# One transformer layer: self-attention, latent cross-attention and top-8 expert FFN

A Trainium2 kernel in raw Bass, and a series of changes to it. Each change is traced through the code, then its result is given.

The 2048 tokens run as four blocks of 512, each made of four tiles that hold two 64-token sequences. Every compute engine has its own program: `linear(0)` and `pairs(0, ...)`, then `cross(b)` and `pairs(b + 1)` in a `Fori` loop with a peeled end, then the expert FFN. In `pairs` the tensor engine makes queries for eight head pairs, VectorE and GpSimd rotate them into `roped`, `latent_q` writes latent queries to two PSUM banks, and ScalarE copies them to `lq`. In `cross`, `scores` writes banks 0 and 1, softmax runs in `e`, `turn` and `context` bring the result to `ct`, and `project` multiplies `ct` with the folded output weights `u_w`. Counting semaphores such as `s_rope`, `s_qr`, `s_lq` and `s_sc`, with thresholds that grow with `b`, order the engines.

## The inputs

The reference program's inputs, by name, type and shape:

~~~text
x: float32 [32, 64, 256]
ctx_512: float32 [32, 64, 64]
L0_attn_Wq: float32 [256, 256]
L0_attn_Wk: float32 [256, 256]
L0_attn_Wv: float32 [256, 256]
L0_attn_Wg: float32 [256, 256]
L0_attn_Wp: float32 [256, 256]
L0_xattn_Wq: float32 [2048, 256]
L0_xattn_w_kc_q: float32 [16, 128, 192]
L0_xattn_w_kc_kv: float32 [16, 128, 64]
L0_xattn_W_qr: float32 [16, 192, 64]
L0_xattn_W_kr: float32 [16, 64, 64]
L0_xattn_Wo: float32 [256, 2048]
L0_ffn_gate_weight: float32 [32, 256]
L0_ffn_gate_up_proj: float32 [32, 192, 256]
L0_ffn_down_proj: float32 [32, 256, 96]
L0_ffn_layer_alpha: float32 []
~~~

## The kernel

This version passes the check below. Parts that the changes do not touch are left out, as marked.

~~~python
from contextlib import ExitStack
import numpy as np
import concourse.bass as bass
from concourse import mybir
F32 = mybir.dt.float32
F32R = mybir.dt.float32r
I32 = mybir.dt.int32
ALU = mybir.AluOpType
ACT = mybir.ActivationFunctionType
AX = mybir.AxisListType.X
P = 128
D = 256
KC = D // P
SEQ = 64
TOKENS = 32 * SEQ
TILES = 4
BT = TILES * P
BLOCKS = TOKENS // BT
SEQS = BT // SEQ
PAIRS = 8
DC = 64
DQ = 192
HALF = DQ // 2
EXPERTS = 32
INTER = 96
TOPK = 8
TAU = 0.05
GROUP = 4
ROWS = GROUP * INTER // P
SHARE = INTER // ROWS
GROUPS = EXPERTS // GROUP
GW = GROUP * INTER
LN_EPS = 1e-5
RMS_EPS = float(np.finfo(np.float32).eps)
RSQRT_SEED = 1597463007.0
def build(nc, a, out, c_dram):
    ctx = ExitStack()
    sb = lambda stack, name, shape, dt=F32: stack.enter_context(nc.sbuf_tensor(name, shape, dt))
    sem = lambda name: ctx.enter_context(nc.semaphore(name))
# ... lines 40 to 120 left out
    GU = KC * 2 * GW
    def gate_up(w, kc, gu, j):
        o = (kc * 2 + gu) * GW + j * P
        return w[:, o:o + P]
    def down(w, j, m):
        o = GU + j * D + m * P
        return w[:, o:o + P]
    ps = ctx.enter_context(nc.psum_tensor("ps", [P, 8, 512], F32))
    bank = lambda i: ps[:, i, :]
    KV_BANKS = (3, 5)
    LOGITS = ps[:, 5, 0:TILES * EXPERTS]
    m_bank = lambda g, h: 4 + (g + h) % 2
    q_bank = lambda p, h: (6 if p < PAIRS - 1 else 2, 7)[h]
    LAST_LOGITS = ps[:, 4, 0:TILES * EXPERTS]
# ... lines 135 to 181 left out
    class Own:
        def __init__(self, eng, s):
            self.eng, self.s, self.n = eng, s, 0
        def step(self, ins):
            ins.then_inc(self.s, 1)
            self.n += 1
            return self.n
        def need(self, n=None):
            self.eng.wait_ge(self.s, self.n if n is None else n)
        def restart(self):
            self.need()
            self.eng.sem_clear(self.s)
            self.n = 0
    def split_matmuls(pe, dst, l_hi, l_lo, r_hi, r_lo, first, last, check=False):
        pe.matmul(dst, l_hi, r_hi, start=first, stop=False, skip_group_check=check)
        pe.matmul(dst, l_hi, r_lo, start=False, stop=False, skip_group_check=check)
# ... lines 198 to 211 left out
    STEPS = 2 * BLOCKS * ROWS
    NB = 2 * BLOCKS
    def place(k):
        return k // (BLOCKS * ROWS) % 2, k // ROWS % BLOCKS, k % ROWS
    cols = lambda n: slice(n * BT, (n + 1) * BT)
    def over_groups(eng, body):
        body(0, True, False)
        with eng.Fori(0, GROUPS // 2 - 2) as i:
            body(i + 1, False, False)
        body(GROUPS // 2 - 1, False, True)
    C_BANKS = (6, 7, 5, 4)
# ... lines 223 to 231 left out
    def cT_out(act, n):
        act.wait_ge(s_q, 24 * BLOCKS)
        act.wait_ge(s_ctp, n + 1)
        act.activation(cT[0:EXPERTS, cols(n)], ps[0:EXPERTS, C_BANKS[n], :], ACT.Copy).then_inc(s_cT, 1)
    def y_hi_out(act, n):
        src = x2T[:] if n == LAST else x2T_all[:, :, cols(n)]
        if n == LAST:
            act.wait_ge(s_x2T, 4 * BLOCKS)
        else:
            act.wait_ge(s_q, 24 * BLOCKS)
            act.wait_ge(s_kept, 32 * LAST + 1)
        act.activation(y_hi[:, :, cols(n)], src, ACT.Copy).then_inc(s_yhi, 1)
    def y_lo_out(pool, n):
        src = x2T[:] if n == LAST else x2T_all[:, :, cols(n)]
        pool.wait_ge(s_yhi, n + 1)
        pool.tensor_tensor(y_lo[:, :, cols(n)], src, y_hi[:, :, cols(n)].bitcast(F32), ALU.subtract).then_inc(s_ylo, 1)
    def f_hi_out(act, w, part):
        s = slice(part * 768, (part + 1) * 768)
        act.activation(f_hi[:, w, s], f_raw[:, w, s], ACT.Copy).then_inc(s_fhi, 1)
    def f_lo_out(pool, w, g):
        pool.wait_ge(s_fhi, g * 3 + 3)
        pool.tensor_tensor(f_lo[:, w], f_raw[:, w], f_hi[:, w].bitcast(F32), ALU.subtract).then_inc(s_flo, 1)
    F_PARTS = 6
    F_LO_STEPS = (5, 15)
    def f_lo_part(dve, w, g, part):
# ... lines 257 to 259 left out
        if part == F_PARTS - 1:
            ins.then_inc(s_flo, 1)
    def h_lo_out(eng, done, k, used=True):
        eng.wait_ge(s_hhi, done + 1)
        if used:
            eng.wait_ge(s_d, done - 2)
        if eng is nc.gpsimd and k == POOL_STEP:
            eng.wait_ge(s_hlo, done)
        eng.tensor_tensor(h_lo[:, k % 3], hc[:, k % 2], h_hi[:, k % 3].bitcast(F32), ALU.subtract).then_inc(s_hlo, 1)
    TURN_C = 7
    X2_STEP, LOGITS_STEP, ROUTE_STEPS = 0, 1, (1, 2, 3, 4, 5, 6)
    FINAL_BANKS = (4, 4, 0, 2)
    POOL_STEP = 17
    FINAL_STEP = 18
    def final_sum(n):
        f = FINAL_BANKS[n]
        return ps[:, f:f + 2, :].rearrange("p k (t d) -> p (k t) d", d=D)
    def ffn_scalar(act, x2T_out):
        def body(it, first, last):
            base = it * STEPS
            def hi(k):
                act.wait_ge(s_hc, base + k + 1)
                if not first or k >= 3:
                    act.wait_ge(s_d, base + k - 2)
                act.activation(h_hi[:, k % 3], hc[:, k % 2], ACT.Copy).then_inc(s_hhi, 1)
            for k in range(STEPS):
                act.wait_ge(s_g, base + k + 1)
# ... lines 287 to 323 left out
        over_groups(act, body)
    def ffn_pool(pool):
        y_lo_out(pool, LAST)
        for k in range(POOL_STEP, STEPS):
            h_lo_out(pool, (GROUPS // 2 - 1) * STEPS + k, k)
    def ffn_sync(sp, keep_x2):
        def load(w, g):
            sp.dma_start(f_raw[:, w, 0:GU], a["L0_ffn_gate_up_proj"][g]).then_inc(s_fload[w], 16)
            sp.dma_start(f_raw[:, w, GU:], a["L0_ffn_down_proj"][g]).then_inc(s_fload[w], 16)
        def load_c(w, g, n):
            rows = c_dram[g, :, cols(n)].unsqueeze(1).broadcast_to((GROUP, SHARE, BT))
            sp.dma_start(cb[:, w, cols(n)], rows).then_inc(s_cb[w][n], 16)
        def store_c(n):
            sp.wait_ge(s_cT, n + 1)
            sp.dma_start(c_dram.rearrange("g e t -> (g e) t")[:, cols(n)], cT[0:EXPERTS, cols(n)]).then_inc(s_cdram, 16)
            sp.wait_ge(s_cdram, 16 * n + 16)
            load_c(0, 0, n)
            load_c(1, 1, n)
        sp.wait_ge(s_qr, PAIRS * BLOCKS)
        sp.wait_ge(s_q, 24 * BLOCKS)
        sp.wait_ge(s_kept, 32 * LAST + 1)
        load(0, 0)
        load(1, 1)
        for n in range(LAST):
            store_c(n)
        keep_x2(LAST)
        store_c(LAST)
        with sp.Fori(0, GROUPS // 2 - 1) as it:
            for w in range(2):
                sp.wait_ge(s_flo, 2 * it + w + 1)
                load(w, 2 * it + w + 2)
            for w in range(2):
                for n in range(BLOCKS):
                    sp.wait_ge(s_hc, it * STEPS + w * (STEPS // 2) + ROWS * (n + 1))
                    load_c(w, 2 * it + w + 2, n)
        for n in range(BLOCKS):
            sp.wait_ge(s_res, TILES * (n + 1) - 2 * (n == LAST))
            if n == LAST:
                sp.wait_ge(s_res_end, 2)
            sp.dma_start(out[n], res[:, n]).then_inc(s_out, 16)
        sp.wait_ge(s_out, 16 * BLOCKS)
    def ffn_vector(dve, own, shift_logits, route):
# ... lines 366 to 383 left out
        def body(it, first, last):
            base = it * STEPS
            def lo(k):
                h_lo_out(dve, base + k, k, not first or k >= 3)
            def accumulate(nb):
# ... lines 389 to 392 left out
                dve.wait_ge(s_acc, it * NB + nb + 1)
                dve.tensor_tensor(acc[:, :, cols(n)], acc[:, :, cols(n)], ps[:, 6:8, :], ALU.add).then_inc(s_acc, 1)
            for k in range(STEPS):
                if (k - 5) % ROWS == 0 and (not first or k >= 5):
# ... lines 397 to 433 left out
    def ffn_tensor(pe, turn_x2, logits):
        def body(it, first, last):
            base = it * STEPS
            def up(k):
# ... lines 438 to 444 left out
                if first and k == 0:
                    pe.wait_ge(s_sub, 8 * BLOCKS)
                if first and k == 1:
                    pe.wait_ge(s_at, 4 * BLOCKS)
# ... lines 449 to 467 left out
            def turn_out(n):
# ... lines 469 to 474 left out
                for t in range(TILES):
                    for m in range(KC):
                        c = n * BT + t * P
                        mm = pe.transpose(ps[:, f + t // 2, (t % 2) * D + m * P:(t % 2) * D + (m + 1) * P],
                                          acc[:, m, c:c + P], ident[:])
                mm.then_inc(s_ft, 1)
# ... lines 481 to 493 left out
                if last and k == FINAL_STEP:
                    turn_out(0)
                if last and k == FINAL_STEP + 3:
                    turn_out(1)
            if last:
                dn(STEPS - 2)
                turn_out(2)
                dn(STEPS - 1)
                turn_out(3)
        over_groups(pe, body)
    block = ctx.enter_context(nc.Block())
    LAST = BLOCKS - 1
    def over_blocks(eng, linear, pairs, cross):
        linear(0)
        pairs(0, False, True)
        with eng.Fori(0, LAST - 1) as b:
            cross(b, True)
            pairs(b + 1, True, True)
        cross(LAST - 1, True)
        pairs(LAST, True, False)
        cross(LAST, False)
    @block.sync
    def _(sp):
        def load_x(b):
            sp.dma_start(xb[:], a["x"][b]).then_inc(s_xb, 16)
        def load_kv(b):
            for h in range(2):
                sp.dma_start(kv[64 * h:64 * h + 64, :, :], a["ctx_512"][b]).then_inc(s_kv, 16)
        load_x(0)
        sp.dma_start(ident[:], a["ident"]).then_inc(s_ident, 16)
        for i, name in enumerate(("L0_attn_Wq", "L0_attn_Wk", "L0_attn_Wv", "L0_attn_Wg")):
            sp.dma_start(raw_w[i], a[name]).then_inc(s_raw0[i], 16)
        sp.dma_start(x2f[:, 0:2048], a["L0_xattn_W_qr"]).then_inc(s_raw2, 16)
        sp.dma_start(x2f[:, 2048:2560], a["L0_xattn_W_kr"]).then_inc(s_raw2, 16)
        for dst, name in ((mask[:], "mask"), (ropek[:], "ropek"), (wp[:], "L0_attn_Wp")):
            sp.dma_start(dst, a[name]).then_inc(s_const, 16)
        load_kv(0)
        sp.dma_start(raw_kcq, a["L0_xattn_w_kc_q"]).then_inc(s_raw1, 16)
        sp.dma_start(raw_wq, a["L0_xattn_Wq"]).then_inc(s_raw1, 16)
        sp.wait_ge(s_wlo, 4)
        sp.dma_start(raw_kv, a["L0_xattn_w_kc_kv"]).then_inc(s_raw3, 16)
        for dst, name in ((ropeq[:], "ropeq"), (rev_index[:], "rev_index"), (gate_w[:], "L0_ffn_gate_weight")):
            sp.dma_start(dst, a[name]).then_inc(s_tables, 16)
        sp.dma_start(alpha[:], a["L0_ffn_layer_alpha"].broadcast_to((P, 1))).then_inc(s_tables, 16)
        sp.wait_ge(s_mps, PAIRS // 2)
        sp.dma_start(raw_wo, a["L0_xattn_Wo"]).then_inc(s_raw3, 16)
        def keep_x2(b):
            sp.wait_ge(s_x2T, 4 * b + 4)
            sp.dma_start(x2T_all[:, :, bass.ts(b, BT)], x2T[:]).then_inc(s_kept, 16)
        def keep_c(b):
            sp.wait_ge(s_c, b + 1)
            sp.dma_start(c_all[:, bass.ts(b, TILES), :], rt[:, 3, :, :]).then_inc(s_kept, 16)
        def next_kv(b):
            sp.wait_ge(s_bd, 2 * b + 2)
            load_kv(b + 1)
        def next_x(b):
            sp.wait_ge(s_r1, 2 * b + 2)
            load_x(b + 1)
        next_x(0)
        with sp.Fori(0, LAST - 1) as b:
            next_kv(b)
            keep_x2(b)
            next_x(b + 1)
            keep_c(b)
        next_kv(LAST - 1)
        keep_x2(LAST - 1)
        keep_c(LAST - 1)
        ffn_sync(sp, keep_x2)
    @block.gpsimd
    def _(pool):
        pool.memset(bd[:, :, :], 0.0).then_inc(s_zero, 1)
        pool.wait_ge(s_const, 3 * 16)
        pool.wait_ge(s_zero, 1)
        cosk = ropek[:, 0, :].unsqueeze(1).broadcast_to((P, SEQS, DC))
        def rope_kv(b):
            pool.wait_ge(s_kv, 32 * b + 32)
            for lo, src in ((0, 32), (32, 0)):
                sink = ropek[:, 1, lo:lo + 32].unsqueeze(1).broadcast_to((P, SEQS, 32))
                pool.tensor_tensor(kt[:, :, lo:lo + 32], kv[:, :, src:src + 32], sink, ALU.mult).then_inc(s_kprod, 1)
            pool.wait_ge(s_kprod, 3 * b + 2)
            pool.tensor_tensor(kv[:], kv[:], cosk, ALU.mult).then_inc(s_kprod, 1)
        def diagonal(b):
            pool.wait_ge(s_kprod, 3 * b + 3)
            for h in range(2):
                r = slice(64 * h, 64 * h + 64)
                if h:
                    pool.wait_ge(s_bd, 2 * b + 1)
                pool.tensor_tensor(bd[r, :, 64 * h:64 * h + 64], kv[r], kt[r], ALU.add).then_inc(s_bd, 1)
            pool.wait_ge(s_bd, 2 * b + 2)
        def linear(b):
            rope_kv(b)
            diagonal(b)
        def pairs(b, later, following):
            if later:
                pool.wait_ge(s_uo, 4 * b)
            for p in range(PAIRS):
                for k in range(2):
                    pool.wait_ge(s_rp, 24 * b + 3 * p + k + 1)
                    if p >= 2 and k == 0:
                        pool.wait_ge(s_qr, 8 * b + p - 1)
                    pool.tensor_tensor(roped[:, p % 2, k], prod[:, 2 * k], prod[:, 2 * k + 1], ALU.add)\
                        .then_inc(s_rope, 1)
        def cross(b, following):
            if following:
                rope_kv(b + 1)
                pool.wait_ge(s_seqfree, b + 1)
                diagonal(b + 1)
            else:
                for n in range(LAST):
                    y_lo_out(pool, n)
                    if n == 0:
                        f_lo_out(pool, 0, 0)
        over_blocks(pool, linear, pairs, cross)
        ffn_pool(pool)
    @block.scalar
    def _(act):
        def squares(b):
            act.wait_ge(s_xb, 16 * b + 16)
            for t in range(TILES):
                act.activation(xn[:, t], xb[:, t], ACT.Square, accum_out=ss[:, t:t + 1]).then_inc(s_ss, 1)
        def xT_hi_out(b, m, s_in, s_done):
            act.wait_ge(s_in, 2 * b + m + 1)
            act.activation(xT_hi[:, m], bank((6, 7)[m]), ACT.Copy).then_inc(s_done, 1)
        def tanh(b, i):
            act.wait_ge(s_pj, 8 * b + i + 1)
            act.activation(qkgv[:, (0, 1, 2, 3, 6, 7, 4, 5)[i]], bank(6 + i % 2), ACT.Tanh, scale=0.5).then_inc(s_th, 1)
        def x2T_out(b, t, f):
            act.wait_ge(s_x2t, 4 * b + t + 1)
            if t == 0:
                act.wait_ge(s_kept, 32 * b + 1)
            act.activation(x2T[:, :, t * P:(t + 1) * P],
                           ps[:, f, 0:KC * P].rearrange("p (c s) -> p c s", c=KC), ACT.Copy).then_inc(s_x2T, 1)
        def bdT_out(b, i):
            act.wait_ge(s_bdt, 2 * b + i + 1)
            act.activation(bdT[:, 4 * i:4 * i + 4, :].rearrange("p s n -> p (s n)"), bank(KV_BANKS[i]), ACT.Copy)\
                .then_inc(s_bdT, 1)
        def a_hi_out(k):
            p, kc = k // KC, k % KC
            act.wait_ge(s_aps, k + 1)
            act.activation(a_hi[:, kc, p, :], ps[:, k % 4, 0:384], ACT.Copy).then_inc(s_ahi, 1)
        def linear(b):
            squares(b)
            def w_hi_out(i):
                act.wait_ge(s_raw0[i], 16)
                act.activation(w_hi[:, i], raw_w[i], ACT.Copy).then_inc(s_whi, 1)
            w_hi_out(0)
            xT_hi_out(b, 0, s_xt, s_xthi)
            xT_hi_out(b, 1, s_xt, s_xthi)
            for i in range(1, 4):
                w_hi_out(i)
            tanh(b, 0)
            tanh(b, 1)
            for g in range(PAIRS // 2):
                act.wait_ge(s_mps, g + 1)
                for h in range(2):
                    act.activation(m_w[64 * h:64 * h + 64, 2 * g:2 * g + 2, :],
                                   ps[64 * h:64 * h + 64, m_bank(g, h), :].rearrange("p (r n) -> p r n", r=2),
                                   ACT.Copy).then_inc(s_m, 1)
            for i in range(2, 6):
                tanh(b, i)
            for k in range(4):
                a_hi_out(k)
            tanh(b, 6)
            tanh(b, 7)
            for k in range(4, 16):
                a_hi_out(k)
            for i in range(PAIRS // 2):
                act.wait_ge(s_ups, i + 1)
                act.activation(u_w[:, 2 * i:2 * i + 2, :], bank(4 + i % 2).rearrange("p (r d) -> p r d", d=D), ACT.Copy)\
                    .then_inc(s_u, 1)
            xT_hi_out(b, 0, s_x1t, s_x1hi)
            xT_hi_out(b, 1, s_x1t, s_x1hi)
            bdT_out(b, 0)
            bdT_out(b, 1)
        def pairs(b, later, following):
            act.wait_ge(s_x1, 4 * b + 4)
            if later:
                x2T_out(b - 1, 2, 5)
            else:
                act.activation(x1[:], xn[:], ACT.Copy).then_inc(s_x1c, 1)
            for p in range(PAIRS):
                act.wait_ge(s_qr, 8 * b + p + 1)
                for h in range(2):
                    for th in range(2):
                        r = 64 * (h ^ th)
                        ins = act.activation(lq[64 * h:64 * h + 64, p, 256 * th:256 * th + 256],
                                             ps[r:r + 64, q_bank(p, h), 0:256], ACT.Copy)
                ins.then_inc(s_lq, 1)
                if later and p == 0:
                    x2T_out(b - 1, 3, 2)
                    act.activation(x1[:], xn[:], ACT.Copy).then_inc(s_x1c, 1)
                if later and p == 2:
                    act.wait_ge(s_lsub, b)
                    act.activation(rt[:, 1], rt[:, 0], ACT.Exp).then_inc(s_lexp, 1)
                if following and p == 1:
                    act.wait_ge(s_x1c, b + 1)
                    squares(b + 1)
        def cross(b, following):
            n = b + 1
            def expo(t):
                for i in range(2):
                    w = e[:, t % 2, i * 512:(i + 1) * 512]
                    act.wait_ge(s_sub, 8 * b + 2 * t + i + 1)
                    act.activation(w, w, ACT.Exp).then_inc(s_exp, 1)
            def turned(t):
                act.wait_ge(s_tp, 4 * b + t + 1)
                act.activation(at[:, t % 2], ps[:, 2:4, :].rearrange("p k (r s) -> p (k r) s", s=P), ACT.Copy)\
                    .then_inc(s_at, 1)
            def context(t):
                for h in range(2):
                    act.wait_ge(s_av, 8 * b + 2 * t + h + 1)
                    act.activation(ct[:, :, 64 * h:64 * h + 64], bank(4 + h).rearrange("p (r s) -> p r s", s=SEQ),
                                   ACT.Copy).then_inc(s_ct, 1)
            xout = lambda t: x2T_out(b, t, 5 if following else 7)
            if following:
                xT_hi_out(n, 0, s_xt, s_xthi)
# ... lines 710 to 735 left out
                bdT_out(n, 1)
            else:
                for m in range(LAST):
                    cT_out(act, m)
# ... lines 740 to 748 left out
                f_hi_out(act, 0, 0)
                turned(2)
                expo(3)
                context(2)
                f_hi_out(act, 0, 1)
                turned(3)
                f_hi_out(act, 0, 2)
                xout(0)
                context(3)
                xout(1)
                y_hi_out(act, 1)
                y_hi_out(act, 2)
        over_blocks(act, linear, pairs, cross)
        ffn_scalar(act, x2T_out)
    @block.vector
    def _(dve):
        own = Own(dve, s_own_v)
        bc = lambda x, n: x.unsqueeze(2).broadcast_to((P, x.shape[1], n))
        def norm_rows(src, t0, n, s_done):
            for t in range(t0, t0 + n):
                own.step(dve.bn_stats(stats[:, t, :], src[:, t]))
            own.need()
            for t in range(t0, t0 + n):
                own.step(dve.bn_aggr(mv[:, t, :], stats[:, t, :]))
            own.need()
            val, y, w = (nt[:, k, t0:t0 + n] for k in range(3))
            own.step(dve.tensor_scalar(val, mv[:, t0:t0 + n, 1], LN_EPS, None, ALU.add))
            if n == 1:
                own.step(dve.tensor_scalar(half, mv[:, t0:t0 + n, 1], LN_EPS, -0.5, ALU.add, ALU.mult))
            rsqrt(dve, own, val, y, w, half if n == 1 else None)
            own.need()
            for t in range(t0, t0 + n):
# ... lines 781 to 790 left out
        def xT_lo_out(b, m, s_in, s_done):
            dve.wait_ge(s_in, 2 * b + m + 1)
            dve.tensor_tensor(xT_lo[:, m], bank(6 + m), xT_hi[:, m].bitcast(F32), ALU.subtract).then_inc(s_done, 1)
# ... lines 794 to 815 left out
        def a_lo_out(k):
            p, kc = k // KC, k % KC
            dve.wait_ge(s_ahi, k + 1)
            dve.tensor_tensor(a_lo[:, kc, p, :], ps[:, k % 4, 0:384], a_hi[:, kc, p, :].bitcast(F32), ALU.subtract)\
                .then_inc(s_alo, 1)
        def linear(b):
            rms(b)
            def w_lo_out(i):
                dve.wait_ge(s_whi, i + 1)
                dve.tensor_tensor(w_lo[:, i], raw_w[i], w_hi[:, i].bitcast(F32), ALU.subtract).then_inc(s_wlo, 1)
            w_lo_out(0)
            xT_lo_out(b, 0, s_xthi, s_xtlo)
            xT_lo_out(b, 1, s_xthi, s_xtlo)
            for i in range(1, 4):
                w_lo_out(i)
            for i in range(6):
                silu(b, i)
            for k in range(8):
                a_lo_out(k)
            dve.wait_ge(s_const, 3 * 16)
            masked(b)
            for k in range(8, 12):
                a_lo_out(k)
            gated(b, 0)
            gated(b, 1)
            for k in range(12, 16):
                a_lo_out(k)
            residual1(b, 0)
            residual1(b, 1)
            norm1(b)
            xT_lo_out(b, 0, s_x1hi, s_x1lo)
            xT_lo_out(b, 1, s_x1hi, s_x1lo)
            dve.wait_ge(s_tables, 4 * 16)
            own.step(dve.tensor_scalar(neg, alpha[:], 0.0, None, ALU.is_lt))
            own.restart()
        t64 = lambda ap: ap.rearrange("p (s n) -> p s n", n=SEQ)
        def times(dst, src, table):
            return dve.tensor_tensor(
                t64(dst), t64(bank(src)), ropeq[:, table, :].unsqueeze(1).broadcast_to((P, SEQS, SEQ)), ALU.mult)
        def pairs(b, later, following):
            own.need()
            for p in range(PAIRS):
                if following and p == 6:
                    rms(b + 1)
                f = 3 * (p % 2)
                for k in range(3):
                    if k < 2:
                        if p >= 1:
                            dve.wait_ge(s_rope, 16 * b + 2 * p - 1 + k)
                        dve.wait_ge(s_q, 24 * b + 3 * p + 2)
                        times(prod[:, 2 * k], f + k, 2 * k)
                        times(prod[:, 2 * k + 1], f + 1 - k, 2 * k + 1).then_inc(s_rp, 1)
                    else:
                        if p >= 2:
                            dve.wait_ge(s_qr, 8 * b + p - 1)
                        dve.wait_ge(s_q, 24 * b + 3 * p + 3)
                        times(roped[:, p % 2, 2], f + 2, 4)
                        times(roped[:, p % 2, 3], f + 2, 5).then_inc(s_rp, 1)
                if later and p == 0:
                    norm2(b - 1, 3)
                if later and p == 2:
                    shift_logits(b - 1, LOGITS)
                if later and 3 <= p < 6:
                    route(b - 1, 2 * p - 6)
                    route(b - 1, 2 * p - 5)
            own.restart()
        heads = lambda ap: ap.rearrange("p (h l) -> p h l", l=SEQ)
        def shift(b, t):
# ... lines 884 to 887 left out
            for i in range(2):
                dve.wait_ge(s_sc, 8 * b + 2 * t + i + 1)
                sc = heads(bank(i))
                m = mx[:, t % 2, 8 * i:8 * i + 8]
# ... lines 892 to 894 left out
                dve.tensor_tensor(heads(e[:, t % 2, i * 512:(i + 1) * 512]), sc, bc(m, SEQ), ALU.subtract)\
                    .then_inc(s_sub, 1)
        def normalise(b, t, halves=(0, 1)):
            for i in halves:
# ... lines 899 to 906 left out
        def residual2(b, t, f):
            dve.wait_ge(s_uo, 4 * b + t + 1)
            if t == 0:
                dve.wait_ge(s_x1c, b + 1)
            dve.tensor_tensor(x1[:, t], ps[:, f, 0:D], x1[:, t], ALU.add).then_inc(s_r2, 1)
        def norm2(b, t):
            dve.wait_ge(s_r2, 4 * b + t + 1)
            own.need()
            norm_rows(x1, t, 1, s_x2)
# ... lines 916 to 918 left out
        def tt(o, x, y, op):
            own.need()
            own.step(dve.tensor_tensor(o, x, y, op))
# ... lines 922 to 930 left out
        def route(b, part):
# ... lines 932 to 974 left out
            else:
# ... lines 976 to 982 left out
                dve.tensor_tensor(r3, r2, rb(2), ALU.mult).then_inc(s_c, 1)
        def cross(b, following):
            n = b + 1
            if following:
                xT_lo_out(n, 0, s_xthi, s_xtlo)
                xT_lo_out(n, 1, s_xthi, s_xtlo)
                shift(b, 0)
                normalise(b, 0)
                silu(n, 0)
                shift(b, 1)
                silu(n, 1)
                silu(n, 2)
                normalise(b, 1)
                silu(n, 3)
                shift(b, 2)
                silu(n, 4)
                residual2(b, 0, 4)
                normalise(b, 2)
                silu(n, 5)
                norm2(b, 0)
                shift(b, 3)
                residual2(b, 1, 4)
                normalise(b, 3, (0,))
                masked(n)
                normalise(b, 3, (1,))
                gated(n, 0)
                gated(n, 1)
                norm2(b, 1)
                residual1(n, 0)
                residual2(b, 2, 4)
                residual1(n, 1)
                norm1(n)
                xT_lo_out(n, 0, s_x1hi, s_x1lo)
                xT_lo_out(n, 1, s_x1hi, s_x1lo)
                residual2(b, 3, 4)
                norm2(b, 2)
            else:
                shift(b, 0)
                normalise(b, 0)
                shift(b, 1)
                normalise(b, 1)
                shift(b, 2)
                residual2(b, 0, 6)
                normalise(b, 2)
                shift(b, 3)
                residual2(b, 1, 6)
                normalise(b, 3)
                norm2(b, 0)
                norm2(b, 1)
                residual2(b, 2, 6)
                norm2(b, 2)
                residual2(b, 3, 6)
                norm2(b, 3)
        over_blocks(dve, linear, pairs, cross)
        ffn_vector(dve, own, shift_logits, route)
    @block.tensor
    def _(pe):
        def turn_x(b, m, s_in, s_done):
            for t in range(TILES):
                pe.wait_ge(s_in, 4 * b + t + 1)
                mm = pe.transpose(ps[:, 6 + m, t * P:(t + 1) * P], xn[:, t, m * P:(m + 1) * P], ident[:])
            mm.then_inc(s_done, 1)
        def projection(b, i):
            w, m = (0, 1, 2, 3)[i // 2], i % 2
            if i == 0:
                pe.wait_ge(s_xtlo, 2 * b + 2)
            if i >= 2:
                pe.wait_ge(s_pa, 6 * b + i - 1)
            if w == 2:
                for t in (2 * m, 2 * m + 1):
                    s = slice(t * P, (t + 1) * P)
                    for kc in range(KC):
                        mm = split_matmuls(pe, ps[:, 6 + m, (t % 2) * D:(t % 2 + 1) * D], xT_hi[:, kc, s],
                                           xT_lo[:, kc, s], w_hi[:, w, kc, :], w_lo[:, w, kc, :],
                                           kc == 0, kc == KC - 1)
            else:
                s = slice(m * P, (m + 1) * P)
                for kc in range(KC):
                    mm = split_matmuls(pe, bank(6 + m), w_hi[:, w, kc, s], w_lo[:, w, kc, s], xT_hi[:, kc, :],
# ... lines 1062 to 1091 left out
        def fold_m():
            pe.wait_ge(s_raw2, 2 * 16)
            for g in range(PAIRS // 2):
                if g >= 2:
                    pe.wait_ge(s_m, 2 * g - 2)
                for p in (2 * g, 2 * g + 1):
                    for k in range(4):
                        for h in range(2):
                            r = slice(64 * h, 64 * h + 64)
                            o = (p % 2 * 4 + k) * DC
                            mm = pe.matmul(ps[r, m_bank(g, h), o:o + DC], l_qr[r, p, k, :], r_kr[r, p, :],
                                           start=True, stop=True)
                mm.then_inc(s_mps, 1)
        def fold_a(k0, k1):
            pe.wait_ge(s_raw1, 32)
            for k in range(k0, k1):
                p, kc = k // KC, k % KC
                if k >= 4:
                    pe.wait_ge(s_alo, k - 3)
                o = ps[:, k % 4, 0:384]
                l = [raw_wq[:, 2 * p + h, kc * P:(kc + 1) * P] for h in range(2)]
                for h in range(2):
                    mm = pe.matmul(o.rearrange("p (k n) -> p k n", k=3)[:, :, 64 * h:64 * h + 64], l[h],
                                   raw_kcq[:, 2 * p + h, :].rearrange("p (k n) -> p k n", k=3),
                                   start=True, stop=True)
                mm.then_inc(s_aps, 1)
        def fold_u():
            pe.wait_ge(s_raw3, 32)
            pe.wait_ge(s_m, PAIRS)
            for i in range(PAIRS // 2):
                if i >= 2:
                    pe.wait_ge(s_u, i - 1)
                for p in (2 * i, 2 * i + 1):
                    for h in range(2):
                        mm = pe.matmul(ps[64 * h:64 * h + 64, 4 + i % 2, (p % 2) * D:(p % 2 + 1) * D],
                                       raw_kv[:, 2 * p + h, :], raw_wo[:, 2 * p + h, :], start=True, stop=True)
                mm.then_inc(s_ups, 1)
        def turn_x2(b, t, f):
            pe.wait_ge(s_x2, 4 * b + t + 1)
            for m in range(KC):
                mm = pe.transpose(ps[:, f, m * P:(m + 1) * P], x1[:, t, m * P:(m + 1) * P], ident[:])
            mm.then_inc(s_x2t, 1)
        def logits(b, place):
            pe.wait_ge(s_x2T, 4 * b + 4)
            for t in range(TILES):
                for kc in range(KC):
                    mm = pe.matmul(place[:, t * EXPERTS:(t + 1) * EXPERTS], x2T[:, kc, t * P:(t + 1) * P],
                                   gate_w[:, kc, :], start=kc == 0, stop=kc == KC - 1)
            mm.then_inc(s_lg, 1)
        def linear(b):
            pe.wait_ge(s_ident, 16)
            turn_x(b, 0, s_xn, s_xt)
            turn_x(b, 1, s_xn, s_xt)
            pe.wait_ge(s_wlo, 1)
            projection(b, 0)
            projection(b, 1)
            fold_m()
            pe.wait_ge(s_wlo, 4)
            for i in range(2, 6):
                projection(b, i)
            fold_a(0, 4)
            projection(b, 6)
            projection(b, 7)
            fold_a(4, 8)
            self_scores(b)
            fold_a(8, 12)
            self_context(b, 0)
            self_context(b, 1)
            fold_a(12, 16)
            pe.wait_ge(s_const, 3 * 16)
            attn_out(b, 0)
            attn_out(b, 1)
            fold_u()
            turn_x(b, 0, s_x1, s_x1t)
            turn_x(b, 1, s_x1, s_x1t)
            pe.wait_ge(s_u, PAIRS // 2)
            pe.wait_ge(s_alo, PAIRS * KC)
            turn_kv(b, 0, KV_BANKS[0])
            turn_kv(b, 1, KV_BANKS[1])
            pe.wait_ge(s_tables, 4 * 16)
            pe.sem_inc(s_kept, 1)
        def pairs(b, later, following):
            def latent_q(p):
                if p == 0:
                    pe.wait_ge(s_bdT, 2 * b + 2)
                if p >= 1:
                    pe.wait_ge(s_lq, 8 * b + p)
                for k in range(4):
                    if k < 2:
                        pe.wait_ge(s_rope, 16 * b + 2 * p + k + 1)
                    elif k == 2:
                        pe.wait_ge(s_rp, 24 * b + 3 * p + 3)
                    if k < 3:
                        pe.nop(nofuse=True)
                    for h in range(2):
                        for th in range(2):
                            i = slice(64 * h, 64 * h + 64)
                            r = 64 * (h ^ th)
                            mm = pe.matmul(ps[r:r + 64, q_bank(p, h), 0:256], m_w[i, p, k * DC:(k + 1) * DC],
                                           roped[i, p % 2, k, 256 * th:256 * th + 256], start=k == 0, stop=k == 3)
                mm.then_inc(s_qr, 1)
            pe.wait_ge(s_x1lo, 2 * b + 2)
            for p in range(PAIRS):
                if p == 1:
                    pe.wait_ge(s_bdT, 2 * b + 2)
                if later and p == 1:
                    turn_x2(b - 1, 2, 5)
                    pe.wait_ge(s_r2, 4 * b)
                    pe.wait_ge(s_ct, 8 * b)
                if p >= 2:
                    pe.wait_ge(s_rp, 24 * b + 3 * p - 3)
                if later and p == 2:
                    turn_x2(b - 1, 3, 2)
                if later and p == 3:
                    logits(b - 1, LOGITS)
                for k in range(3):
                    if later and k == 2 and p in (1, 2):
                        pe.wait_ge(s_x2T, 4 * b - 2 + p)
                    if later and k == 2 and p == 3:
                        pe.wait_ge(s_lsub, b)
                    s = slice(k * P, (k + 1) * P)
                    for kc in range(KC):
                        mm = split_matmuls(pe, bank(3 * (p % 2) + k), a_hi[:, kc, p, s], a_lo[:, kc, p, s],
                                           xT_hi[:, kc, :], xT_lo[:, kc, :], kc == 0, kc == KC - 1)
                    mm.then_inc(s_q, 1)
                if p >= 1:
                    latent_q(p - 1)
            latent_q(PAIRS - 1)
        def cross(b, following):
            n = b + 1
            def scores(t):
                pe.wait_ge(s_rp, 24 * b + 24)
                for p in range(PAIRS):
                    if t >= 1 and p % 4 == 0:
                        pe.wait_ge(s_sub, 8 * b + 2 * t - 1 + p // 4)
                    if t == 0:
                        pe.wait_ge(s_lq, 8 * b + p + 1)
                    for h in range(2):
                        mm = pe.matmul(ps[64 * h:64 * h + 64, p // 4, (p % 4) * P:(p % 4 + 1) * P],
                                       lq[:, p, t * P + 64 * h:t * P + 64 * h + 64], bdT[:, 2 * t + h, :],
                                       start=True, stop=True)
                    if p % 4 == 3:
                        mm.then_inc(s_sc, 1)
            def turn(t):
                for p in range(PAIRS):
                    if p % 4 == 0:
                        pe.wait_ge(s_nrm, 8 * b + 2 * t + p // 4 + 1)
                    mm = pe.transpose(ps[:, 2 + p // 4, (p % 4) * P:(p % 4 + 1) * P], e[:, t % 2, p * P:(p + 1) * P],
                                      ident[:])
                mm.then_inc(s_tp, 1)
            def context(t):
                pe.wait_ge(s_at, 4 * b + t + 1)
                if following and t >= 1:
                    pe.wait_ge(s_r2, 4 * b + t)
                if not following and t == 0:
                    pe.wait_ge(s_cT, LAST)
                for h in range(2):
                    if following and t == 3 and h == 1:
                        pe.wait_ge(s_x2T, 4 * b + 2)
                    if not following and t >= 1:
                        pe.wait_ge(s_ct, 8 * b + 2 * t)
                    pe.matmul(bank(4 + h), bd[:, 2 * t + h, :], at[:, t % 2, :, 64 * h:64 * h + 64],
                              start=True, stop=True).then_inc(s_av, 1)
            def project(t):
                f = 4 if following else 6
                pe.wait_ge(s_ct, 8 * b + 2 * t + 2)
                if not following and t >= 1:
                    pe.wait_ge(s_r2, 4 * b + t)
                for p in range(PAIRS):
                    mm = pe.matmul(ps[:, f, 0:D], ct[:, p, :], u_w[:, p, :], start=p == 0, stop=p == PAIRS - 1)
                mm.then_inc(s_uo, 1)
            def xout(t):
                if following:
                    pe.wait_ge(s_ct, 8 * b + 6)
                if t >= 1:
                    pe.wait_ge(s_x2T, 4 * b + t)
                turn_x2(b, t, 5 if following else 7)
            if following:
                pe.wait_ge(s_lq, 8 * b + 7)
                turn_x(n, 0, s_xn, s_xt)
                pe.wait_ge(s_lq, 8 * b + 8)
                turn_x(n, 1, s_xn, s_xt)
                scores(0)
# ... lines 1275 to 1310 left out
                turn_kv(n, 1, KV_BANKS[1])
            else:
                pe.wait_ge(s_lq, 8 * b + 7)
                turn_c(pe, 0)
                pe.wait_ge(s_lq, 8 * b + 8)
                turn_c(pe, 1)
                pe.wait_ge(s_rp, 24 * b + 24)
# ... lines 1318 to 1324 left out
                project(0)
                context(1)
                scores(3)
                turn(2)
                project(1)
                context(2)
                turn(3)
                project(2)
                xout(0)
                context(3)
                xout(1)
                project(3)
        over_blocks(pe, linear, pairs, cross)
        ffn_tensor(pe, turn_x2, logits)
    ctx.close()
def _constants():
    f = np.float32
    c = {"ident": np.eye(P, dtype=f)}
    j, i = np.arange(P)[:, None], np.arange(P)[None, :]
    c["mask"] = ((j // SEQ == i // SEQ) & (j <= i)).astype(f)
    def table(dim):
        inv = (f(1.0) / np.power(f(10000.0), np.arange(0, dim, 2, dtype=f) / f(dim))).astype(f)
        ang = np.repeat(np.arange(SEQ, dtype=f)[:, None] * inv[None, :], 2, axis=1)
        return np.sin(ang).astype(f), np.cos(ang).astype(f)
    sin, cos = table(DQ)
    low, high = np.arange(0, 64), np.arange(64, 96)
    rows = np.stack([cos[:, low], -sin[:, low], cos[:, low + HALF], sin[:, low + HALF],
                     np.concatenate([cos[:, high], cos[:, high + HALF]], 1),
                     np.concatenate([sin[:, high + HALF], -sin[:, high]], 1)])
    c["ropeq"] = np.ascontiguousarray(np.tile(rows.transpose(2, 0, 1), (2, 1, 1))).astype(f)
    sin, cos = table(DC)
    sin = np.concatenate([-sin[:, :32], sin[:, 32:]], 1)
    c["ropek"] = np.ascontiguousarray(np.tile(np.stack([cos, sin], axis=1), (2, 1, 1))).astype(f)
    c["rev_index"] = np.tile(np.arange(EXPERTS, 0, -1, dtype=f)[None], (P, 1))
    return c
def kernel(**inputs):
    import concourse.bacc as bacc
    from concourse.bass_utils import run_bass_kernel_spmd as run
    x = {k: np.asarray(v) for k, v in inputs.items()}
    tiles = lambda w: w.reshape(-1, P, w.shape[-1]).transpose(1, 0, 2)
# ... lines 1365 to 1385 left out
    aps = {n: nc.dram_tensor("in_" + n, v.shape, mybir.dt.from_np(v.dtype), kind="ExternalInput").ap()
           for n, v in arrays.items()}
    out = nc.dram_tensor("out", (BLOCKS, P, TILES, D), F32, kind="ExternalOutput").ap()
    c_dram = nc.dram_tensor("routing", (GROUPS, GROUP, TOKENS), F32).ap()
# ... lines 1390 to 1393 left out
~~~

## The check

Each version is built for the chip and then run in the instruction-level simulator with its race detector on. The run must end, and the outputs must be finite and agree with the reference within bounds. A version can fail by a data race (a PSUM bank conflict among them), a semaphore race, a deadlock, NaN or inf, wrong values, a read of memory that it has not written, or a refusal by the build. The simulator fills memory that was never written with NaN and refuses most reads of bytes that still belong to an earlier tile.

## Change 1, to the kernel above

~~~diff
--- before.py
+++ after.py
@@ -673,12 +673,12 @@
                 act.activation(x1[:], xn[:], ACT.Copy).then_inc(s_x1c, 1)
             for p in range(PAIRS):
                 act.wait_ge(s_qr, 8 * b + p + 1)
-                for h in range(2):
-                    for th in range(2):
-                        r = 64 * (h ^ th)
-                        ins = act.activation(lq[64 * h:64 * h + 64, p, 256 * th:256 * th + 256],
-                                             ps[r:r + 64, q_bank(p, h), 0:256], ACT.Copy)
-                ins.then_inc(s_lq, 1)
+                if p < PAIRS - 1:
+                    act.activation(lq[:, p].rearrange("p (h n) -> p h n", h=2), ps[:, 6:8, 0:256], ACT.Copy)\
+                        .then_inc(s_lq, 1)
+                else:
+                    act.activation(lq[:, p, 0:256], ps[:, q_bank(p, 0), 0:256], ACT.Copy)
+                    act.activation(lq[:, p, 256:512], ps[:, q_bank(p, 1), 0:256], ACT.Copy).then_inc(s_lq, 1)
                 if later and p == 0:
                     x2T_out(b - 1, 3, 2)
                     act.activation(x1[:], xn[:], ACT.Copy).then_inc(s_x1c, 1)
@@ -1221,17 +1221,22 @@
             n = b + 1
             def scores(t):
                 pe.wait_ge(s_rp, 24 * b + 24)
-                for p in range(PAIRS):
-                    if t >= 1 and p % 4 == 0:
-                        pe.wait_ge(s_sub, 8 * b + 2 * t - 1 + p // 4)
-                    if t == 0:
-                        pe.wait_ge(s_lq, 8 * b + p + 1)
-                    for h in range(2):
-                        mm = pe.matmul(ps[64 * h:64 * h + 64, p // 4, (p % 4) * P:(p % 4 + 1) * P],
-                                       lq[:, p, t * P + 64 * h:t * P + 64 * h + 64], bdT[:, 2 * t + h, :],
-                                       start=True, stop=True)
-                    if p % 4 == 3:
-                        mm.then_inc(s_sc, 1)
+                if t >= 1:
+                    pe.wait_ge(s_sub, 8 * b + 2 * t)
+                pe.nop(nofuse=True)
+                for j in range(PAIRS):
+                    if t == 0 and j < 4:
+                        pe.wait_ge(s_lq, 8 * b + 5 + j)
+                        pe.nop(nofuse=True)
+                    for r in (0, 1) if j < 7 else (1, 0):
+                        p, h, i = (j + 4 * r) % 8, r ^ (t // 2), slice(64 * r, 64 * r + 64)
+                        for odd in range(2):
+                            o = p % 4 * P + 64 * (h)
+                            c = 256 * h + t % 2 * P + 64 * odd
+                            mm = pe.matmul(ps[64 * odd:64 * odd + 64, p // 4, o:o + 64], lq[i, p, c:c + 64],
+                                           bdT[i, 2 * t + odd, i], start=True, stop=True)
+                        if j == 7:
+                            mm.then_inc(s_sc, 1)
             def turn(t):
                 for p in range(PAIRS):
                     if p % 4 == 0:
~~~

The change copies latent queries into `lq` by whole banks and splits each `scores` matmul into 64-row ones, pairing chunk `j` with `j + 4`. Two things are to be checked: whether neighbouring matmuls of different row halves, from `j` of 3 to 4 included, always write different banks, and whether each `s_sc` increment follows the last write to the bank that `shift` then reads.

The pair is `p = (j + 4 * r) % 8` and the bank is `p // 4`. For `j` of 0 to 3, row half 0 takes `p` of 0 to 3 in bank 0 and row half 1 takes 4 to 7 in bank 1. From `j` = 4 they exchange: row half 0 takes 4 to 7 in bank 1, row half 1 takes 0 to 3 in bank 0. So `j` = 3 ends with rows 64 to 127 writing `p` = 7 to bank 1, and `j` = 4 begins with rows 0 to 63 writing `p` = 4 to bank 1, both reaching partitions 0 to 63.

The waits inside the loop stand under `j < 4`, so nothing separates the two. The Trainium skill's PSUM page says that matmuls from different row tiles must not write one bank and quadrant at once, and that software must order them.

At `j` = 7 the order is `(1, 0)`. Row half 1 writes `p` = 3, the last write to bank 0, then row half 0 writes `p` = 7, the last to bank 1. The two `s_sc` increments match `shift`. The race is at `j` = 4, in bank 1 of `ps`.

Verdict: it fails with a data race.

Result: the version failed with a data race.

~~~text
PsumBankConflict: PSUM bank conflict (core 0): PE WRITE(ps) and the earlier PE WRITE(ps) both use PSUM bank 1, partitions 0-31, and nothing orders them: the earlier instruction is PE instruction #515 and engine PE is only synchronized with PE instructions through #492. PSUM collision: two Tensor Engine matmuls from different row tiles (stationary operands at SBUF partitions 64 and 0, tiling mode 64x64) write the same PSUM bank quadrant (partitions 0-63 and 0-63) without ordering. The PE array runs different row tiles of one tiling mode concurrently; on trn2 this is NRT error 1004 (PSUM_COLLISION) at 4 or more fp32 columns per matmul and silently wrong sums at 1-2 columns. Order the two with a semaphore wait, or put them on different banks. (neuron-cc's scheduler fences such pairs, in a pass concourse does not run; Tile serializes the accesses to each PSUM bank.)
[cut]
~~~

## Change 2, to the kernel above

This one passes the check and is taken as given; some later changes start from it.

~~~diff
--- before.py
+++ after.py
@@ -673,12 +673,12 @@
                 act.activation(x1[:], xn[:], ACT.Copy).then_inc(s_x1c, 1)
             for p in range(PAIRS):
                 act.wait_ge(s_qr, 8 * b + p + 1)
-                for h in range(2):
-                    for th in range(2):
-                        r = 64 * (h ^ th)
-                        ins = act.activation(lq[64 * h:64 * h + 64, p, 256 * th:256 * th + 256],
-                                             ps[r:r + 64, q_bank(p, h), 0:256], ACT.Copy)
-                ins.then_inc(s_lq, 1)
+                if p < PAIRS - 1:
+                    act.activation(lq[:, p].rearrange("p (h n) -> p h n", h=2), ps[:, 6:8, 0:256], ACT.Copy)\
+                        .then_inc(s_lq, 1)
+                else:
+                    act.activation(lq[:, p, 0:256], ps[:, q_bank(p, 0), 0:256], ACT.Copy)
+                    act.activation(lq[:, p, 256:512], ps[:, q_bank(p, 1), 0:256], ACT.Copy).then_inc(s_lq, 1)
                 if later and p == 0:
                     x2T_out(b - 1, 3, 2)
                     act.activation(x1[:], xn[:], ACT.Copy).then_inc(s_x1c, 1)
@@ -1121,10 +1121,11 @@
             for i in range(PAIRS // 2):
                 if i >= 2:
                     pe.wait_ge(s_u, i - 1)
-                for p in (2 * i, 2 * i + 1):
+                for c in (2 * i, 2 * i + 1):
                     for h in range(2):
-                        mm = pe.matmul(ps[64 * h:64 * h + 64, 4 + i % 2, (p % 2) * D:(p % 2 + 1) * D],
-                                       raw_kv[:, 2 * p + h, :], raw_wo[:, 2 * p + h, :], start=True, stop=True)
+                        head = 4 * (c % 4) + 2 * h + c // 4
+                        mm = pe.matmul(ps[64 * h:64 * h + 64, 4 + i % 2, (c % 2) * D:(c % 2 + 1) * D],
+                                       raw_kv[:, head, :], raw_wo[:, head, :], start=True, stop=True)
                 mm.then_inc(s_ups, 1)
         def turn_x2(b, t, f):
             pe.wait_ge(s_x2, 4 * b + t + 1)
@@ -1221,17 +1222,22 @@
             n = b + 1
             def scores(t):
                 pe.wait_ge(s_rp, 24 * b + 24)
+                if t >= 1:
+                    pe.wait_ge(s_sub, 8 * b + 2 * t)
+                pe.nop(nofuse=True)
                 for p in range(PAIRS):
-                    if t >= 1 and p % 4 == 0:
-                        pe.wait_ge(s_sub, 8 * b + 2 * t - 1 + p // 4)
                     if t == 0:
                         pe.wait_ge(s_lq, 8 * b + p + 1)
-                    for h in range(2):
-                        mm = pe.matmul(ps[64 * h:64 * h + 64, p // 4, (p % 4) * P:(p % 4 + 1) * P],
-                                       lq[:, p, t * P + 64 * h:t * P + 64 * h + 64], bdT[:, 2 * t + h, :],
-                                       start=True, stop=True)
-                    if p % 4 == 3:
-                        mm.then_inc(s_sc, 1)
+                        pe.nop(nofuse=True)
+                    for r in range(2):
+                        i = slice(64 * r, 64 * r + 64)
+                        for odd in range(2):
+                            c = 256 * (r ^ t // 2) + t % 2 * P + 64 * odd
+                            o = 64 * (p)
+                            mm = pe.matmul(ps[64 * odd:64 * odd + 64, r, o:o + 64], lq[i, p, c:c + 64],
+                                           bdT[i, 2 * t + odd, i], start=True, stop=True)
+                        if p == PAIRS - 1:
+                            mm.then_inc(s_sc, 1)
             def turn(t):
                 for p in range(PAIRS):
                     if p % 4 == 0:
@@ -1257,8 +1263,9 @@
                 pe.wait_ge(s_ct, 8 * b + 2 * t + 2)
                 if not following and t >= 1:
                     pe.wait_ge(s_r2, 4 * b + t)
-                for p in range(PAIRS):
-                    mm = pe.matmul(ps[:, f, 0:D], ct[:, p, :], u_w[:, p, :], start=p == 0, stop=p == PAIRS - 1)
+                for c in range(PAIRS):
+                    mm = pe.matmul(ps[:, f, 0:D], ct[:, c, :], u_w[:, (c + 4 * (t // 2)) % 8, :],
+                                   start=c == 0, stop=c == PAIRS - 1)
                 mm.then_inc(s_uo, 1)
             def xout(t):
                 if following:
~~~

## Change 3, to the kernel above

~~~diff
--- before.py
+++ after.py
@@ -1121,10 +1121,11 @@
             for i in range(PAIRS // 2):
                 if i >= 2:
                     pe.wait_ge(s_u, i - 1)
-                for p in (2 * i, 2 * i + 1):
+                for c in (2 * i, 2 * i + 1):
                     for h in range(2):
-                        mm = pe.matmul(ps[64 * h:64 * h + 64, 4 + i % 2, (p % 2) * D:(p % 2 + 1) * D],
-                                       raw_kv[:, 2 * p + h, :], raw_wo[:, 2 * p + h, :], start=True, stop=True)
+                        head = 4 * (c % 4) + 2 * h + c // 4
+                        mm = pe.matmul(ps[64 * h:64 * h + 64, 4 + i % 2, (c % 2) * D:(c % 2 + 1) * D],
+                                       raw_kv[:, head, :], raw_wo[:, head, :], start=True, stop=True)
                 mm.then_inc(s_ups, 1)
         def turn_x2(b, t, f):
             pe.wait_ge(s_x2, 4 * b + t + 1)
@@ -1181,8 +1182,6 @@
                         pe.wait_ge(s_rope, 16 * b + 2 * p + k + 1)
                     elif k == 2:
                         pe.wait_ge(s_rp, 24 * b + 3 * p + 3)
-                    if k < 3:
-                        pe.nop(nofuse=True)
                     for h in range(2):
                         for th in range(2):
                             i = slice(64 * h, 64 * h + 64)
~~~

The change reorders the heads that `fold_u` puts into `u_w` and removes the `pe.nop` after the waits in `latent_q`. Two things are to be checked: whether each `u_w` chunk holds the heads of the `ct` chunk that `project` multiplies with it, and whether the matmuls on both row halves of `roped` stay behind the `s_rope` and `s_rp` waits without the `pe.nop`.

`scores` in this kernel writes pair `p` to bank `p // 4` at column `(p % 4) * P`, with head `2p` in the first 64 columns and `2p + 1` in the next. `shift` puts bank `i` at `i * 512` of `e`, `turn` transposes 128 columns per pair, and `context` keeps that index. So `ct[:, p, :]` holds heads `2p` and `2p + 1`, and `project` multiplies it with `u_w[:, p, :]`.

`fold_u` now fills chunk `c` with `head = 4 * (c % 4) + 2 * h + c // 4`. Chunk 0 gets heads 0 and 2, chunk 1 gets 4 and 6, chunk 4 gets 1 and 3. Only head 0 in chunk 0 and head 15 in chunk 7 meet their own context; the other 14 are multiplied by another head's weights.

In `latent_q` the stationary operand is `m_w`, complete since `fold_u` waited for `s_m` at 8, and `roped` is the moving one. The Trainium skill's TensorE page says that matmuls start in program order, so both row halves stay behind each wait. The wrong sums reach `x1` through `residual2`.

Verdict: it gives wrong values.

Result: the version gave wrong values.

~~~text
output 0 (32, 64, 256): relative error 4.103e-01 (under 2e-2 is asked for); farthest at (25, 44, 193): 1.7741166353225708 for -2.3415071964263916
~~~

## Change 4, on top of change 2

~~~diff
--- before.py
+++ after.py
@@ -1121,11 +1121,10 @@
             for i in range(PAIRS // 2):
                 if i >= 2:
                     pe.wait_ge(s_u, i - 1)
-                for c in (2 * i, 2 * i + 1):
+                for p in (2 * i, 2 * i + 1):
                     for h in range(2):
-                        head = 4 * (c % 4) + 2 * h + c // 4
-                        mm = pe.matmul(ps[64 * h:64 * h + 64, 4 + i % 2, (c % 2) * D:(c % 2 + 1) * D],
-                                       raw_kv[:, head, :], raw_wo[:, head, :], start=True, stop=True)
+                        mm = pe.matmul(ps[64 * h:64 * h + 64, 4 + i % 2, (p % 2) * D:(p % 2 + 1) * D],
+                                       raw_kv[:, 2 * p + h, :], raw_wo[:, 2 * p + h, :], start=True, stop=True)
                 mm.then_inc(s_ups, 1)
         def turn_x2(b, t, f):
             pe.wait_ge(s_x2, 4 * b + t + 1)
@@ -1263,9 +1262,8 @@
                 pe.wait_ge(s_ct, 8 * b + 2 * t + 2)
                 if not following and t >= 1:
                     pe.wait_ge(s_r2, 4 * b + t)
-                for c in range(PAIRS):
-                    mm = pe.matmul(ps[:, f, 0:D], ct[:, c, :], u_w[:, (c + 4 * (t // 2)) % 8, :],
-                                   start=c == 0, stop=c == PAIRS - 1)
+                for p in range(PAIRS):
+                    mm = pe.matmul(ps[:, f, 0:D], ct[:, p, :], u_w[:, p, :], start=p == 0, stop=p == PAIRS - 1)
                 mm.then_inc(s_uo, 1)
             def xout(t):
                 if following:
~~~

The change returns `fold_u` and `project` to plain pair order and leaves the bank-per-row-half `scores` as it is. Two things are to be checked: whether the heads in `u_w[:, p, :]` are those that `scores`, `turn` and `context` leave in `ct[:, p, :]`, and whether that match holds for `t` of 2 and 3, where `r ^ t // 2` exchanges the heads of the banks.

`latent_q` leaves head `h` of a pair in bank `q_bank(p, h)`, and the copy puts that bank at columns `256 * h` of `lq`. `scores` reads `256 * (r ^ t // 2)` and writes bank `r` at column `64 * p`. For `t` of 0 and 1, bank 0 thus holds the even heads of all eight pairs and bank 1 the odd ones. `turn` takes 128 columns, which are two neighbouring pairs of one bank, and `context` keeps the chunk index. So `ct[:, 0, :]` holds heads 0 and 2, and `ct[:, 4, :]` heads 1 and 3. `fold_u` now puts heads 0 and 1 in `u_w[:, 0, :]` and 8 and 9 in `u_w[:, 4, :]`. Only heads 0 and 15 meet their own weights.

For `t` of 2 and 3 the banks exchange heads: `ct[:, 0, :]` holds 1 and 3, `ct[:, 4, :]` holds 0 and 2. `project` indexes `u_w[:, p, :]` without `t`, so no head matches there. Every tile adds contexts multiplied by other heads' output weights, and `residual2` carries the sums into `x1`.

Verdict: it gives wrong values.

Result: the version gave wrong values.

~~~text
output 0 (32, 64, 256): relative error 4.175e-01 (under 2e-2 is asked for); farthest at (22, 11, 79): -1.013441562652588 for 2.248234987258911
~~~

## Change 5, on top of change 2

~~~diff
--- before.py
+++ after.py
@@ -503,14 +503,12 @@
         over_groups(pe, body)
     block = ctx.enter_context(nc.Block())
     LAST = BLOCKS - 1
-    def over_blocks(eng, linear, pairs, cross):
+    def over_blocks(linear, pairs, cross):
         linear(0)
         pairs(0, False, True)
-        with eng.Fori(0, LAST - 1) as b:
+        for b in range(LAST):
             cross(b, True)
-            pairs(b + 1, True, True)
-        cross(LAST - 1, True)
-        pairs(LAST, True, False)
+            pairs(b + 1, True, b + 1 < LAST)
         cross(LAST, False)
     @block.sync
     def _(sp):
@@ -550,14 +548,12 @@
             sp.wait_ge(s_r1, 2 * b + 2)
             load_x(b + 1)
         next_x(0)
-        with sp.Fori(0, LAST - 1) as b:
+        for b in range(LAST):
             next_kv(b)
             keep_x2(b)
-            next_x(b + 1)
+            if b + 1 < LAST:
+                next_x(b + 1)
             keep_c(b)
-        next_kv(LAST - 1)
-        keep_x2(LAST - 1)
-        keep_c(LAST - 1)
         ffn_sync(sp, keep_x2)
     @block.gpsimd
     def _(pool):
@@ -603,7 +599,7 @@
                     y_lo_out(pool, n)
                     if n == 0:
                         f_lo_out(pool, 0, 0)
-        over_blocks(pool, linear, pairs, cross)
+        over_blocks(linear, pairs, cross)
         ffn_pool(pool)
     @block.scalar
     def _(act):
@@ -758,7 +754,7 @@
                 xout(1)
                 y_hi_out(act, 1)
                 y_hi_out(act, 2)
-        over_blocks(act, linear, pairs, cross)
+        over_blocks(linear, pairs, cross)
         ffn_scalar(act, x2T_out)
     @block.vector
     def _(dve):
@@ -1033,7 +1029,7 @@
                 norm2(b, 2)
                 residual2(b, 3, 6)
                 norm2(b, 3)
-        over_blocks(dve, linear, pairs, cross)
+        over_blocks(linear, pairs, cross)
         ffn_vector(dve, own, shift_logits, route)
     @block.tensor
     def _(pe):
@@ -1182,8 +1178,6 @@
                         pe.wait_ge(s_rope, 16 * b + 2 * p + k + 1)
                     elif k == 2:
                         pe.wait_ge(s_rp, 24 * b + 3 * p + 3)
-                    if k < 3:
-                        pe.nop(nofuse=True)
                     for h in range(2):
                         for th in range(2):
                             i = slice(64 * h, 64 * h + 64)
@@ -1224,11 +1218,9 @@
                 pe.wait_ge(s_rp, 24 * b + 24)
                 if t >= 1:
                     pe.wait_ge(s_sub, 8 * b + 2 * t)
-                pe.nop(nofuse=True)
                 for p in range(PAIRS):
                     if t == 0:
                         pe.wait_ge(s_lq, 8 * b + p + 1)
-                        pe.nop(nofuse=True)
                     for r in range(2):
                         i = slice(64 * r, 64 * r + 64)
                         for odd in range(2):
@@ -1341,7 +1333,7 @@
                 context(3)
                 xout(1)
                 project(3)
-        over_blocks(pe, linear, pairs, cross)
+        over_blocks(linear, pairs, cross)
         ffn_tensor(pe, turn_x2, logits)
     ctx.close()
 def _constants():
~~~

The change unrolls the block loops of every engine in Python and removes the `pe.nop` calls from `latent_q` and `scores`. Two things are to be checked: whether the matmuls on both row halves stay behind the waits for `roped` and `lq` without the `pe.nop`, and whether the unrolled loops issue each block's steps with the same `b`, `later` and `following` as before.

In `latent_q` the moving operand is `roped` and the stationary one `m_w`, finished since `fold_u` waited for `s_m` at 8. In `scores` the stationary operand is `lq`. The floating types that the kernel defines are `F32` and `F32R`, whose matmuls load their own stationary operand, so no separate weight load can run ahead. The Trainium skill's TensorE page states that matmuls start in program order. The waits on `s_rope`, `s_rp`, `s_lq` and `s_sub` all remain, each ahead of the first matmul that needs it, and row half 1 starts after row half 0. The halves also keep separate banks: `q_bank(p, h)` by `h`, and bank `r` in `scores`.

`LAST` is 3. The old loop made `b` of 0 and 1, then the tail ran `cross(2, True)` and `pairs(3, True, False)`. `range(LAST)` gives `cross` for 0, 1, 2 and `pairs` for 1, 2, 3 with `b + 1 < LAST` true, true, false. The sync engine issues `next_x(b + 1)` for 0 and 1 only. `own.restart()` still ends every `pairs`, so its counts begin at zero there.

Verdict: it passes the check.

Result: the version passed the check.

## Change 6, to the kernel above

~~~diff
--- before.py
+++ after.py
@@ -1257,8 +1257,9 @@
                 pe.wait_ge(s_ct, 8 * b + 2 * t + 2)
                 if not following and t >= 1:
                     pe.wait_ge(s_r2, 4 * b + t)
-                for p in range(PAIRS):
-                    mm = pe.matmul(ps[:, f, 0:D], ct[:, p, :], u_w[:, p, :], start=p == 0, stop=p == PAIRS - 1)
+                for c in range(PAIRS):
+                    mm = pe.matmul(ps[:, f, 0:D], ct[:, c, :], u_w[:, (c + 4 * (t // 2)) % 8, :],
+                                   start=c == 0, stop=c == PAIRS - 1)
                 mm.then_inc(s_uo, 1)
             def xout(t):
                 if following:
~~~

The change makes `project` take `u_w` chunks at an offset of four when `t` is 2 or 3, with `fold_u` and `scores` untouched. Two things are to be checked: whether the rotated `u_w` chunk holds the heads of `ct[:, c, :]` for those `t`, and whether the order in which `scores` places heads depends on `t // 2` as the rotation assumes.

In this kernel `scores` writes pair `p` to bank `p // 4` at column `(p % 4) * P`. `shift` maps bank `i` to columns `i * 512` of `e`, `turn` transposes `e[:, t % 2, p * P:(p + 1) * P]`, and `context` keeps the index, so `ct[:, c, :]` holds heads `2c` and `2c + 1`. `fold_u` puts the same two heads into `u_w[:, c, :]`. With `t` of 2 or 3, `t // 2` is 1 and `project` takes `u_w[:, (c + 4) % 8, :]`. Chunk 0, heads 0 and 1, meets the weights of heads 8 and 9; chunk 4 meets those of heads 0 and 1. No chunk meets its own.

The tile index enters the matmuls of `scores` as the column offset `t * P + 64 * h` of `lq` and the sequence `2 * t + h` of `bdT`. Both select tokens. The output bank and column depend on `p` alone, and the copy to `lq` writes head `h` to rows `64 * h` for both token halves, so nothing exchanges heads for later tiles. Tiles 0 and 1 are right, while tiles 2 and 3 of every block get wrong sums.

Verdict: it gives wrong values.

Result: the version gave wrong values.

~~~text
output 0 (32, 64, 256): relative error 3.053e-01 (under 2e-2 is asked for); farthest at (21, 41, 231): 2.013300657272339 for -1.3523004055023193
~~~
